# A change to a kernel

A Trainium2 kernel in raw Bass. Each change is traced through the code before it is run; then its result is given, and at the end why.

## The inputs

From the reference program:

~~~python
kernel_name = 'mk_gps_d2_gnn_r8_e9a270'
~~~

The reference program's inputs, by name, type and shape:

~~~text
x: float32 [1250, 512]
src: int32 [21250]
dst: int32 [21250]
L0_gnn_Wl1: float32 [512, 512]
L0_gnn_bl1: float32 [512]
L0_gnn_Wr1: float32 [512, 512]
L0_gnn_Wl2: float32 [512, 512]
L0_gnn_bl2: float32 [512]
L0_gnn_Wr2: float32 [512, 512]
L0_mix_Wq: float32 [512, 512]
L0_mix_Wk: float32 [512, 512]
L0_mix_Wv: float32 [512, 512]
L0_mix_W1: float32 [512, 512]
L0_mix_W2: float32 [512, 512]
L0_ffn_Wg: float32 [512, 8]
L0_ffn_bg: float32 [8]
L0_ffn_W1: float32 [8, 512, 256]
L0_ffn_b1: float32 [8, 256]
L0_ffn_W2: float32 [8, 256, 512]
L0_ffn_b2: float32 [8, 512]
L1_gnn_W1: float32 [512, 1024]
L1_gnn_b1: float32 [1024]
L1_gnn_W2: float32 [1024, 512]
L1_gnn_b2: float32 [512]
L1_mix_W_qk: float32 [1024, 512]
L1_ffn_ln_g: float32 [512]
L1_ffn_ln_b: float32 [512]
L1_ffn_Wq: float32 [512, 512]
L1_ffn_Wk: float32 [512, 512]
L1_ffn_Wv: float32 [512, 512]
L1_ffn_Wo: float32 [512, 512]
L1_ffn_qn_g: float32 [64]
L1_ffn_kn_g: float32 [64]
L1_ffn_gate_W: float32 [512, 8]
L1_ffn_gate_b: float32 [8]
L1_ffn_W1: float32 [8, 512, 256]
L1_ffn_b1: float32 [8, 256]
L1_ffn_W2: float32 [8, 256, 512]
L1_ffn_b2: float32 [8, 512]
~~~

## The kernel

This version passes the check below. Parts that the changes do not touch are left out, as marked.

~~~python
from contextlib import ExitStack
import concourse.bass as bass
from concourse import mybir
F32 = mybir.dt.float32
F32R = mybir.dt.float32r
BF16 = mybir.dt.bfloat16
F16 = mybir.dt.float16
I32 = mybir.dt.int32
ALU = mybir.AluOpType
ACT = mybir.ActivationFunctionType
AX_X = mybir.AxisListType.X
N = 1250
D = 512
TILE = 125
NT = N // TILE
# ... lines 16 to 23 left out
SETS, ST, SPAN = 34, 5, 48
# ... lines 25 to 32 left out
def build(nc, x, src, dst, L0_gnn_Wl1, L0_gnn_bl1, L0_gnn_Wr1, L0_gnn_Wl2, L0_gnn_bl2, L0_gnn_Wr2,
# ... lines 34 to 40 left out
    with ctx:
# ... lines 42 to 80 left out
        zero = at("zero", [128, 8], F32, m + 1088)
# ... lines 82 to 106 left out
        AT = at("AT", [125, NT, N], F32R, A0)
        AT32 = at("AT32", [125, NT, N], F32, A0)
# ... lines 109 to 111 left out
        setI = at("setI", [SETS, 125 * ST], I32, e0 + 2048)
        srcR = at("srcR", [85, 2, 125], F32, e0 + 7072)
        dstR = at("dstR", [85, 2, 125], F32, e0 + 8096)
        setR = at("setR", [SETS, 125 * ST], F32, e0 + 9120)
        srcF = at("srcF", [125, 170], F32, e0 + 14144)
        dstF = at("dstF", [125, 170], F32, e0 + 14848)
        gst = at("gst", [SETS, 8], F32, e0 + 15552)
        gD = at("gD", [SETS, 2 * SETS], F32, e0 + 11648)
        wB = at("wB", [125, 40], F32, e0 + 11936)
        rows = at("rows", [125, 2 * SETS + 8], F32, e0 + 12128)
        offs = at("offs", [125, SETS * ST], F32, e0 + 12448)
        tileno = at("tileno", [125, SETS * ST], F32, e0 + 13152)
        above = at("above", [125, SETS * ST, NT - 1], F32, e0 + 2048)
# ... lines 125 to 133 left out
        inTile = at("inTile", [125, SETS * ST], F32, M0)
        place_ = at("place", [125, SETS * ST], F32, M0 + 704)
# ... lines 136 to 161 left out
        before = at("before", [125, E, E], F32, r0 + 1664)
# ... lines 163 to 261 left out
        const_ready = sem("const_ready")
# ... lines 263 to 276 left out
        wt_out = [sem("wt_out0"), sem("wt_out1")]
# ... lines 278 to 286 left out
        at_zero = sem("at_zero")
# ... lines 288 to 356 left out
        for i in range(NT):
            if i + 1 < NT:
                plan_ring([("q", i + 1)])
            plan_ring(torch_after(i) + [("qt", i), ("mo", i)])
# ... lines 361 to 365 left out
        BESIDE = [("y1", i) for i in range(NT)] + [("r1", f, c) for f in range(FB) for c in range(3)]
        plan_ring(BESIDE, (4, 5, 6, 7))
        BY_DVE = [g for g in range(SETS) if g % 3 == 2]
# ... lines 369 to 373 left out
        def beside_after(g):
            n0, n1 = ((g + k) * (len(BESIDE) - 2) // SETS + 2 for k in (0, 1))
            return BESIDE[n0:n1]
# ... lines 377 to 397 left out
        X_LOADS = ["x", "xmix", "xr2", "xq", "xa3", "xm1"]
        X_STORES = ["xmix", "xn", "xm0", "xq", "xa3", "xm1"]
# ... lines 400 to 515 left out
        def completed(eng, key, later=0):
            b, n = place[key]
            eng.wait_ge(filled[b], later + n)
        def carried(eng, key, later=0):
            b, n = place[key]
            eng.wait_ge(drained[b], later + n)
# ... lines 522 to 525 left out
        def row(v, parts=TILE):
            return v.rearrange("(a n) -> a n", a=1).broadcast_to((parts, v.shape[0]))
# ... lines 528 to 543 left out
        def x_stored(eng, key):
            r, n = out_no[key]
            eng.wait_ge(x_out[r], 16 * n)
# ... lines 547 to 560 left out
        def _(sp):
# ... lines 562 to 585 left out
                    sp.dma_start(Wvp.lo32[:], natural(L0_mix_Wv)).then_inc(unit_in[1], 16)
                elif i == 4:
                    load_vectors()
                elif i == 5:
                    sp.dma_start(rawq[:], natural(L0_mix_Wq)).then_inc(rawq_in, 16)
            def load_raw(n):
                sp.dma_start(wraw[n % 2][:], natural(torch_w[names[n]])).then_inc(wraw_in[n % 2], 16)
            def store_transpose(n):
                for b in range(FB):
                    carried(sp, ("wt", names[n], b))
                if n + 2 < len(names):
                    load_raw(n + 2)
                sp.dma_start(natural(WT[names[n]]), wout[n % 2][:]).then_inc(wt_out[n % 2], 16)
            def load_edges():
                hv = lambda a: a.rearrange("(h p c) -> p h c", h=2, c=125)
                sp.dma_start(srcI[:], hv(src)).then_inc(idx_in, 16)
                sp.dma_start(dstI[:], hv(dst)).then_inc(idx_in, 16)
                sp.dma_start(setI[:], dst.rearrange("(g c) -> g c", g=SETS)).then_inc(idx_in, 16)
            def load_unit(name, view):
                region = unit_no[name][0]
                sp.dma_start((WA, WB)[region].lo32[:], view).then_inc(unit_in[region], 16)
            def expert_w1(region, W1, e):
                sp.dma_start(W1P[region].lo32[:], W1[bass.ds(e, 1)].rearrange("a (b p) n -> p (a b) n", p=128))\
                    .then_inc(w_in[region][0], 16)
            def expert_w2(region, W2, e):
                sp.dma_start(W2P[region].lo32[:], W2[bass.ds(e, 1)].rearrange("a (b p) n -> p (a b) n", p=128))\
                    .then_inc(w_in[region][1], 16)
            def expert_into(region, W1, W2, e):
                expert_w1(region, W1, e)
                expert_w2(region, W2, e)
            def load_transposed(name):
                n = names.index(name)
                sp.wait_ge(wt_out[n % 2], 16 * (n // 2 + 1))
                load_unit(name, natural(WT[name]))
            completed(sp, ("xt", 0, NT - 1))
            sp.wait_ge(ln_lo, NT)
            sp.dma_start(bl2B[:], row(L0_gnn_bl2)).then_inc(row_in, 16)
            for i in range(NT + 1):
                if i < NT:
                    if i >= 2:
                        sp.wait_ge(x_out[i % 2], 16 * (i // 2))
                    load_x(("xmix", i), xin, i)
                if i == 1:
                    completed(sp, ("cx", FB - 1))
                    load_raw(0)
                    load_raw(1)
                    load_edges()
                if i >= 1:
                    for _, name, ib in torch_after(i - 1):
                        if ib == FB - 1:
                            store_transpose(names.index(name))
                    carried(sp, ("mo", i - 1))
                    sp.dma_start(xav[i - 1], xt_[(i - 1) % 2][:]).then_inc(x_out[(i - 1) % 2], 16)
                    if i == 7:
                        load_transposed("Wl1")
                    if i == NT - 1:
# ... lines 642 to 647 stand in the diff
            def store_tile(stage, i, view, ring):
                r, n = out_no[(stage, i)]
                sp.dma_start(view[i], ring[r][:]).then_inc(x_out[r], 16)
            sp.wait_ge(ones_ready, 2)
            sp.dma_start(Xn[N:N + 1, :], zeros[0:1, :]).then_inc(moe_placed, 16)
            completed(sp, ("y1", NT - 1))
            load_transposed("Wl2")
            completed(sp, ("r1", FB - 1, 2))
            for i in (NT - 2, NT - 1):
                x_stored(sp, ("xmix", i))
            xap = xa.rearrange("(t p) d -> p t d", p=TILE)
            for r, part in enumerate(PARTS):
                t0, t1 = part[0], part[-1] + 1
                sp.dma_start(XR[:, t0:t1, :], xap[:, t0:t1, :]).then_inc(x_in[r], 16)
            sp.dma_start(WgP[0].lo32[:], natural(L0_ffn_Wg)).then_inc(moe_in[0], 16)
            sp.dma_start(bgB[0][:], row(L0_ffn_bg)).then_inc(moe_in[0], 16)
            sp.wait_ge(a1_ready, 3 * FB)
            load_transposed("Wr2")
            def stream(stage, before, src_, dst_, ring, computed, also=None):
                for i in range(NT - (WIDE if before in WIDE_STAGES else 2), NT):
                    x_stored(sp, (before, i))
                for i in range(WIDE - 1):
                    load_tile(stage, i, src_, ring)
                for i in range(NT):
                    computed(i)
                    store_tile(stage, i, dst_, ring)
                    if i + WIDE - 1 < NT:
                        if i >= 1:
                            x_stored(sp, (stage, i - 1))
                            if also:
                                also(i - 1)
                        load_tile(stage, i + WIDE - 1, src_, ring)
            completed(sp, ("r2", NT - 1))
            for e in range(E):
                sp.dma_start(W2all[:, e, :, :], natural(L0_ffn_W2[e])).then_inc(moe_placed, 16)
            xnv = Xn[0:N, :].rearrange("(t p) d -> t p d", p=TILE)
            for i in range(NT):
                r, n = out_no[("xn", i)]
                sp.wait_ge(ln_xnf, lnno[(1, i)] + 1)
                sp.dma_start(xnv[i], xnS[:, i, :]).then_inc(x_out[r], 16)
            def load_experts(s, W1, W2):
                with sp.Fori(0, PAIRS) as k:
                    completed(sp, ("hd", s, 1, 1, 2), k * 4)
                    for e in range(2):
                        expert_w1(1 - e, W1, k * 2 + (e + 2))
                    for e in range(2):
                        completed(sp, ("eo", s, e, NT - 1), k * 4)
                        expert_w2(1 - e, W2, k * 2 + (e + 2))
            def over_parts(v, w):
                return v.rearrange("(a e) n -> a (e n)", a=1).broadcast_to((128, w))
            completed(sp, ("a2", NT - 1))
            for e in range(E):
                sp.dma_start(W1all[:, e, :, :], natural(L0_ffn_W1[e])).then_inc(moe_placed, 16)
            sp.dma_start(B1all[:].rearrange("p e n -> p (e n)"), over_parts(L0_ffn_b1, E * HID)).then_inc(moe_placed, 16)
            carried(sp, ("a2", NT - 1))
# ... lines 703 to 716 left out
            for i in range(NT - WIDE, NT):
                x_stored(sp, ("xm0", i))
            for i in range(NT + 1):
                if i < NT:
                    if i >= 2:
                        x_stored(sp, ("xq", i - 2))
# ... lines 723 to 746 left out
            for i in range(NT - WIDE, NT):
                x_stored(sp, ("xa3", i))
# ... lines 749 to 753 left out
            expert_into(0, L1_ffn_W1, L1_ffn_W2, 1)
            for r, part in enumerate(PARTS):
                t0, t1 = part[0], part[-1] + 1
                sp.dma_start(X3[:, t0:t1, :], xfp[:, t0:t1, :]).then_inc(x_in[r], 16)
            load_experts(1, L1_ffn_W1, L1_ffn_W2)
            outv = out.rearrange("(t p) d -> t p d", p=TILE)
            for i in range(NT):
                r, n = out_no[("xm1", i)]
                carried(sp, ("eo", 1, 7, i))
                sp.dma_start(outv[i], X3[:, i, :]).then_inc(x_out[r], 16)
            for i in range(NT - WIDE, NT):
                x_stored(sp, ("xm1", i))
        @block.gpsimd
        def _(pool):
            steps = [0]
            def link(ins):
                steps[0] += 1
                ins.then_inc(pool_step, 1)
                pool.wait_ge(pool_step, steps[0])
            link(pool.memset(ident[:], 0.0))
            pool.affine_select(out=ident[:], in_=ident[:], compare_op=ALU.not_equal, fill=1.0, base=0,
                               pattern=[[-1, 128]], channel_multiplier=1).then_inc(const_ready, 1)
            pool.wait_ge(const_ready, 1)
            link(pool.memset(ones2[:], 1.0))
            link(pool.memset(zero[:], 0.0))
            link(pool.memset(causal[:], 0.0))
            link(pool.affine_select(out=causal[:], in_=causal[:], compare_op=ALU.is_ge, fill=-1e30, base=0,
                                    pattern=[[-1, 125]], channel_multiplier=1))
            link(pool.tensor_copy(identb[:], ident[:]))
            def rounded(pair):
                was = pair.lo32[:]
                none = zero[0:was.shape[0], 0:1].broadcast_to((was.shape[0], was.shape[1] * was.shape[2]))\
                    .rearrange("p (b n) -> p b n", b=was.shape[1])
                return pool.tensor_tensor(pair.hi[:], was, none, ALU.add)
            def split(name):
                region, landed_, _ = unit_no[name]
                pair = unit_pair(name)
                pool.wait_ge(unit_in[region], landed_)
                rounded(pair).then_inc(unit_hi, 1)
                pool.wait_ge(unit_hi, unit_no[name][2])
                pool.tensor_tensor(pair.lo[:], pair.lo32[:], pair.hi32[:], ALU.subtract).then_inc(unit_ready, 1)
            split("W1")
            split("Wv")
            completed(pool, ("c1", FB - 1))
            link(pool.iota(iota[:], pattern=[[1, N]], base=0, channel_multiplier=0,
                           allow_small_or_imprecise_dtypes=True))
            link(pool.iota(bW[:, 0:NT], pattern=[[WIN, NT]], base=0, channel_multiplier=0,
                           allow_small_or_imprecise_dtypes=True))
            link(pool.iota(iotaw[:], pattern=[[1, WIN]], base=0, channel_multiplier=0,
                           allow_small_or_imprecise_dtypes=True))
            link(pool.memset(bW[:, NT - 1:NT], float(LASTWIN)))
            for dst_, n_, step_, base_ in ((iotaP, NT * SPAN, 1, 0), (iotaT, TILE, 1, 0), (starts, NT - 1, TILE, TILE)):
                link(pool.iota(dst_[:], pattern=[[step_, n_]], base=base_, channel_multiplier=0,
                               allow_small_or_imprecise_dtypes=True))
            pool.memset(onesA[:], 1.0).then_inc(const_ready, 1)
# ... lines 809 to 815 stand in the diff
            pool.memset(zeros[:], 0.0).then_inc(ones_ready, 1)
            pool.wait_ge(edge_tiles, SETS * ST)
            for name in ("Wl2", "Wr2"):
                split(name)
            def split_gate_weights(s):
                pool.wait_ge(moe_in[s], 48)
                for n, pair in enumerate((WgP[s], b2P[s])):
                    rounded(pair).then_inc(wg_hi, 1)
                    pool.wait_ge(wg_hi, n + 1)
                    pool.tensor_tensor(pair.lo[:], pair.lo32[:], pair.hi32[:], ALU.subtract).then_inc(wg_ready, 1)
            def split_experts(s):
                def part(e, e_, m):
                    region = 1 - e % 2
                    pair = (W1P, W2P)[m][region]
                    pool.wait_ge(w_in[region][m], (e_ - e % 2) * 8 + 16)
                    rounded(pair).then_inc(w_hi[m], 1)
                    pool.wait_ge(w_hi[m], e_ + 1)
                    pool.tensor_tensor(pair.lo[:], pair.lo32[:], pair.hi32[:], ALU.subtract).then_inc(w_ready[m], 1)
                for e in range(2):
                    part(e, e, 0)
                    part(e, e, 1)
                with pool.Fori(0, PAIRS) as k:
                    for m in range(2):
                        for e in (2, 3):
                            part(e, k * 2 + e, m)
            completed(pool, ("r2", NT - 1))
            pool.iota(iota8[:], pattern=[[1, E]], base=0, channel_multiplier=0,
                      allow_small_or_imprecise_dtypes=True).then_inc(ones_ready, 1)
            link(pool.memset(onesF[:], 1.0))
            link(pool.memset(tri[:], 1.0))
            link(pool.affine_select(out=tri[:], in_=tri[:], compare_op=ALU.is_gt, fill=0.0, base=0,
                                    pattern=[[1, TILE]], channel_multiplier=-1))
            link(pool.memset(cumA[:, 0:PAD + 1, :], 0.0))
            link(pool.memset(cumB[:, 0:PAD, :], 0.0))
            link(pool.iota(iotaR[:], pattern=[[1, 128]], base=0, channel_multiplier=0,
                           allow_small_or_imprecise_dtypes=True))
            link(pool.iota(ids[:], pattern=[[TILE, NT]], base=-N, channel_multiplier=1,
                           allow_small_or_imprecise_dtypes=True))
            pool.iota(levels[:], pattern=[[1, 32]], base=0, channel_multiplier=0,
                      allow_small_or_imprecise_dtypes=True).then_inc(ones_ready, 1)
            pool.wait_ge(routed, 3)
            pool.wait_ge(moe_placed, 16)
            for i in range(NT - WIDE, NT):
                x_stored(pool, ("xn", i))
            for n in range(SLOTS):
                if n >= NXS:
                    completed(pool, ("xA", n - NXS))
                pool.indirect_dma_start(out=xs[n % NXS][:], out_offset=None, in_=Xn[:],
                                        in_offset=bass.IndirectOffsetOnAxis(ap=idx[:, n:n + 1], axis=0))\
                    .then_inc(rows_in[n % NXS], 16)
            def x_plus_acc(s, i):
                carried(pool, ("eo", s, 6, i))
                x_landed(pool, ("xm1", i))
                pool.tensor_tensor(X3[:, i, :], X3[:, i, :], acc[:, i, :], ALU.add).then_inc(x2_sum, 1)
            def row_taken(t):
# ... lines 871 to 893 left out
            for i in range(NT - WIDE, NT):
                x_stored(pool, ("xm0", i))
# ... lines 896 to 958 left out
            def split_wo(n):
                part, kb = wo_work[n]
                if part == "hi":
                    pool.wait_ge(wo_in, 16)
                    pool.tensor_tensor(Wo.hi[:, kb, :], Wo.lo32[:, kb, :], zero[:, 0:1].broadcast_to((128, D)),
# ... lines 964 to 980 left out
        def _(act):
            def hi(key, dst_, src_):
                completed(act, key)
                act_his.append(key)
                act.activation(dst_, src_, ACT.Copy).then_inc(hi_done, 1)
# ... lines 986 to 994 left out
            def work_hi(key):
# ... lines 996 to 998 left out
                elif key[0] == "mi":
                    b = key[1]
                    act.wait_ge(mi_sum, b + 1)
                    act.activation(MI.hi[:, b, :], MI.lo32[:, b, :], ACT.Copy).then_inc(mi_hi, 1)
# ... lines 1003 to 1005 left out
            for i in range(NT + 1):
                if i + 1 < NT:
                    ln_sqrt(0, i + 1)
                if i < NT:
                    act.wait_ge(ln_xnf, i + 1)
                    act.activation(xn.hi[:, i, :], xnf[i % 2][:], ACT.Copy).then_inc(ln_hi, 1)
# ... lines 1012 to 1014 left out
                        work_hi(key)
            def k_exp(b):
                act.wait_ge(k_max, b + 1)
                if b >= 2:
                    completed(act, ("kt", b - 2, 2))
                o_ = 8 * (b % 2)
                for c, (o, w) in enumerate(CH):
                    drain(act.activation(kT[b % 2][:, o:o + w], bank(("k", b, c))[:, 0:w], ACT.Exp,
                                         bias=cols[:, o_ + 3:o_ + 4],
                                         accum_out=cols[:, o_ + 4 + c:o_ + 5 + c]), ("k", b, c))
            def c1_turned(b):
                hi(("c1t", b), c1[b % 2].hi[:], bank(("c1t", b)).rearrange("p (c d) -> p c d", c=FB))
            def context_hi(b):
                carried(act, ("cx", b))
                act.activation(ctxp.hi[:, b, :], cxt[:], ACT.Copy).then_inc(cx_hi, 1)
            k_exp(0)
            for b in range(FB):
                if b > 0:
                    completed(act, ("c1", b - 1))
                for q in range(3):
                    n = min(4, NT - 4 * q)
                    key = ("kt", b, q)
                    hi(key, ek.hi[:, 4 * q:4 * q + n, :],
                       bank(key)[0:TILE, 0:128 * n].rearrange("p (t d) -> p t d", t=n))
                if b > 0:
                    c1_turned(b - 1)
                if b + 1 < FB:
                    k_exp(b + 1)
                if b > 0:
                    context_hi(b - 1)
                completed(act, ("c1", b))
                if b > 0:
                    completed(act, ("c1t", b - 1))
                drain(act.activation(c1f[:], bank(("c1", b)), ACT.Copy), ("c1", b))
            c1_turned(FB - 1)
            def q_exp(i):
                act.wait_ge(q_max, i + 1)
                if i >= 2:
                    completed(act, ("qt", i - 2))
                c = 16 + 4 * (i % 2)
                drain(act.activation(qe[i % 2][:], bank(("q", i))[0:TILE, :], ACT.Exp,
                                     bias=cols[0:TILE, c:c + 1], accum_out=cols[0:TILE, c + 1:c + 2]), ("q", i))
            q_exp(0)
            context_hi(FB - 1)
            for i in range(NT):
                if i + 1 < NT:
                    q_exp(i + 1)
                for key in torch_after(i):
                    _, name, ib = key
                    n = names.index(name)
                    completed(act, key)
                    if n >= 2 and ib == 0:
                        act.wait_ge(wt_out[n % 2], 16 * (n // 2))
                    drain(act.activation(wout[n % 2][:, ib, :], bank(key), ACT.Copy), key)
                if i >= 2:
# ... lines 1070 to 1085 stand in the diff
                    act.wait_ge(all_rel, w + 1)
                    with act.Fori(0, GROUPS) as g:
                        act.wait_ge(all_tiles, w * (GROUPS * GT) + g * GT + 1)
                        for t in range(GT):
                            ins = act.activation(ohd[0][:, t, :], iotaw[:], ACT.Square,
                                                 bias=rel[:, bass.ds(g * GT + t, 1)])
                        ins.then_inc(all_squared, 1)
                        act.wait_ge(all_squared, w * GROUPS + g + 1)
                        act.activation(ohd[0][:], ohd[0][:], ACT.Relu, bias=1.0, scale=-1.0).then_inc(all_dst, 1)
            def set_still(g):
                if g in BY_DVE:
                    return
                if g >= NSTILL:
                    act.wait_ge(edge_tiles, ST * (g - NSTILL + 1))
                n = g + 1 - sum(d < g for d in BY_DVE)
                s_ = still[g % NSTILL]
                for t in range(ST):
                    ins = act.activation(s_[:, t, :], iotaT[:], ACT.Square, scale=-1.0,
                                         bias=inTile[:, g * ST + t:g * ST + t + 1])
                ins.then_inc(still_squared, 1)
                act.wait_ge(still_squared, n)
                act.activation(s_[:], s_[:], ACT.Relu, bias=1.0, scale=-1.0).then_inc(still_by_act, 1)
            def pair_high():
                act.wait_ge(wr1_in, 16)
                act.activation(WB.hi[:], WB.lo32[:], ACT.Copy).then_inc(pair_hi, 1)
            def beside_out(key):
                if key[0] == "y1":
                    hi(key, y.hi[:, key[1], :], bank(key)[0:TILE, :])
                else:
                    _, f, c = key
                    o, w = CH[c]
                    completed(act, key)
                    drain(act.activation(hT.lo32[:, f, o:o + w], bank(key)[:, 0:w], ACT.Identity,
# ... lines 1119 to 1124 stand in the diff
                if g == 2:
                    pair_high()
                for key in BESIDE[:2] if g == 0 else beside_after(g - 1):
                    beside_out(key)
            act.wait_ge(deg_ready, 1)
            act.activation(dinc[:], dinc[:], ACT.Sqrt).then_inc(deg_root, 1)
            act.wait_ge(ones_ready, 1)
            act.wait_ge(moe_placed, 16)
            act.wait_ge(still_by_act, SETS - len(BY_DVE))
            n = 0
            for f in range(FB):
                for c, (o, w) in enumerate(CH):
                    n += 1
                    act.wait_ge(a1_sum, n)
                    act.activation(hT.hi[:, f, o:o + w], hT.lo32[:, f, o:o + w], ACT.Relu).then_inc(a1_hi, 1)
            act.wait_ge(deg_ready, 2)
            act.activation(CNTB[:], CNTB[:], ACT.Sqrt).then_inc(deg_root, 1)
            for i in range(NT):
                hi(("y2", i), y.hi[:, i, :], bank(("y2", i))[0:TILE, :])
            ln_sqrt(1, 0)
            for i in range(NT):
                if i + 1 < NT:
                    ln_sqrt(1, i + 1)
                key = ("xt", 1, i)
                completed(act, key)
                if i >= 2:
                    act.wait_ge(lg_tiles, i - 1)
                drain(act.activation(xT1[i % 2][:], bank(key)[:, 0:FB * TILE].rearrange("p (b n) -> p b n", b=FB),
                                     ACT.Copy), key)
            def gate_exp(s):
                act.wait_ge(lg_less, s + 1)
                act.activation(ex[s][:], lgt[s][:], ACT.Exp).then_inc(lg_exp, 1)
            def acc_starts(s):
                for c, (o, w) in enumerate(CH):
                    hi(("gt", s, c), gT[s].hi[:, o:o + w], bank(("gt", s, c))[0:E, 0:w])
                for i in range(NT):
                    key = ("ac", s, i)
                    completed(act, key)
                    drain(act.activation(acc[:, i, :], bank(key)[0:TILE, :], ACT.Copy), key)
            def hidden(s, e, e_, later, func):
                act.wait_ge(bias_placed, e_ + 1)
                for f in range(2):
                    if f == 1 and e == 0:
                        gate_exp(s)
                    for c, (o, w) in enumerate(CH):
                        key = ("hd", s, e, f, c)
                        completed(act, key, later)
                        b_ = BIAS + 2 * (e % 2) + f
                        drain(act.activation(hE[e % 2].lo32[:, f, o:o + w], bank(key)[:, 0:w], func,
                                             bias=cols[:, b_:b_ + 1]), key)
            def hiddens(s, func):
                hidden(s, 0, 0, 0, func)
                acc_starts(s)
                with act.Fori(0, PAIRS) as k:
                    hidden(s, 1, k * 2 + 1, k * 4, func)
# ... lines 1180 to 1182 left out
            for n in range(SLOTS + 3):
                if n < SLOTS:
# ... lines 1185 to 1188 left out
                    drain(act.activation(xsT[n % 2][:], bank(key).rearrange("p (b n) -> p b n", b=FB), ACT.Copy), key)
# ... lines 1190 to 1197 left out
            def qk_high(b):
                if b == 0:
                    act.wait_ge(unit_in[1], unit_no["Wqk1"][1])
                act.activation(WB.hi[:, b, :], WB.lo32[:, b, :], ACT.Copy).then_inc(pair_hi, 1)
            ln_sqrt(2, 0)
            for i in range(NT + 1):
                if i >= 1:
                    ln_T_hi(2, i - 1, xnT)
                if i < NT:
                    act.wait_ge(ln_xnf, lnno[(2, i)] + 1)
                    act.activation(xn2.hi[:, i, :], xnm[i % 2][:], ACT.Copy).then_inc(ln_hi, 1)
# ... lines 1209 to 1213 left out
            for i in range(NT):
# ... lines 1215 to 1219 left out
                act.activation(kp[i % 2].hi[:], kx[i % 3][:], ACT.Copy).then_inc(k_hi, 1)
# ... lines 1221 to 1227 left out
            def q_his(g, f):
                carried(act, ("q2", g, f))
                act.activation(q2[g % 2].hi[:, f, :], q2[g % 2].lo32[:, f, :], ACT.Copy).then_inc(q_hi, 1)
            for g in range(NQ):
# ... lines 1232 to 1236 left out
                for i in (2 * g, 2 * g + 1):
                    act.wait_ge(xs_scaled, i + 1)
                    act.activation(xn2.hi[:, i, :], xn2.lo32[:, i, :], ACT.Copy).then_inc(xs_hi, 1)
            for n, (f, c) in enumerate(HX):
                o, w = CH[c]
                carried(act, ("z", f, c))
                act.activation(zT.hi[:, f, o:o + w], zT.lo32[:, f, o:o + w], ACT.Copy).then_inc(z_hi, 1)
            x_stored(act, ("xq", NT - 2))
            x_stored(act, ("xq", NT - 1))
            for hf in range(2):
                for f, c in HX:
# ... lines 1248 to 1254 left out
                    act.activation(h1T.hi[:, f, o:o + w], h1T.lo32[:, f, o:o + w], ACT.Copy).then_inc(h1_hi, 1)
                for i in range(NT):
                    key = ("yy", hf, i)
                    if hf == 0:
                        completed(act, key)
                        drain(act.activation(y3.lo32[:, i, :], bank(key)[0:TILE, :], ACT.Copy,
                                             scale=dinc[:, i:i + 1]), key)
                    else:
                        carried(act, key)
                        act.activation(y3.hi[:, i, :], y3.lo32[:, i, :], ACT.Copy).then_inc(y3_hi, 1)
            def gained(i):
# ... lines 1266 to 1274 left out
                act.activation(hxT.hi[:, :, sl], hxT.lo32[:, :, sl], ACT.Copy).then_inc(hx_hi, 1)
            def v_out(i):
                completed(act, ("pv", i))
                drain(act.activation(V32[:, i, :], bank(("pv", i))[0:TILE, :], ACT.Copy), ("pv", i))
# ... lines 1279 to 1307 left out
            for n, (s, w, i) in enumerate(UNIT_TILES):
# ... lines 1309 to 1316 left out
                act.activation(dst_[up, even, sl], t_[up], ACT.Copy, scale=g_[up])
                act_his.append(key)
                act.activation(dst_[down, odd, sl], t_[down], ACT.Copy, scale=g_[down]).then_inc(hi_done, 1)
                if n + 2 < len(UNIT_TILES):
                    roots(UNIT_TILES[n + 2][0], UNIT_TILES[n + 2][2])
                if w == "k":
                    act.wait_ge(hi_done, len(act_his))
                    act.activation(KA[down, even, sl], KA32[up, even, sl], ACT.Copy)
                    act.activation(KA[up, odd, sl], KA32[down, odd, sl], ACT.Copy).then_inc(k_twice, 1)
# ... lines 1326 to 1331 left out
            def sums(n):
# ... lines 1333 to 1338 left out
                act.activation(SUM[up, 0:w], bank(("ov", b, c, 0))[down, 0:w], ACT.Copy)
                act.activation(SUM[down, 0:w], bank(("ov", b, c, 1))[up, 0:w], ACT.Copy).then_inc(sums_out, 1)
            def out_hi(n):
# ... lines 1342 to 1345 left out
                act.activation(OT[:, b, 0, o:o + w], OT32[:, b, 1, o:o + w], ACT.Copy).then_inc(ot_hi, 1)
            def tops(n):
# ... lines 1348 to 1354 left out
                act.activation(QX[n % 2][DH:DH + 1, 0, 0:w], bank(key)[0:1, 0:w], ACT.Copy)
                drain(act.activation(QX[n % 2][0:1, 1, 0:w], bank(key)[32:33, 0:w], ACT.Copy), key)
# ... lines 1357 to 1377 left out
        def _(dve):
# ... lines 1379 to 1494 left out
            def edge_rows():
# ... lines 1496 to 1501 left out
                for a in range(2):
                    dve.tensor_scalar(gD[:, a * SETS:(a + 1) * SETS], ident[0:SETS, 0:SETS], gst[:, a:a + 1],
                                      None, ALU.mult).then_inc(idx_f, 1)
            def edge_windows():
# ... lines 1506 to 1509 left out
                drain(dve.tensor_copy(rows[:, 0:2 * SETS], bank(("wv",))[0:TILE, 0:2 * SETS]), ("wv",))
                carried(dve, ("wv",))
                least, most = rows[:, 0:SETS], rows[:, SETS:2 * SETS]
                link(dve.tensor_scalar(wB[:, 0:SETS], least, float(LASTSPAN), None, ALU.min))
                link(dve.tensor_copy(wins[0:1, 0:SETS], wB[0:1, 0:SETS]))
                link(dve.tensor_tensor(most, most, wB[:, 0:SETS], ALU.subtract))
                link(dve.tensor_reduce(rows[:, 2 * SETS:2 * SETS + 1], most, AX_X, ALU.max))
                link(dve.tensor_scalar(flags[0:1, 20:21], rows[0:1, 2 * SETS:2 * SETS + 1], float(SPAN - 1), None,
                                       ALU.is_le))
                def per_edge(a, n, axis):
                    return a.rearrange("p (t a) -> p t a" if axis else "p (a t) -> p a t", a=1).broadcast_to((TILE, *n))
                link(dve.tensor_tensor(above[:], per_edge(srcF[:], (SETS * ST, NT - 1), 1),
                                       per_edge(starts[:], (SETS * ST, NT - 1), 0), ALU.is_ge))
# ... lines 1523 to 1525 left out
                link(dve.tensor_tensor(offs[:].rearrange("p (g t) -> p g t", g=SETS),
                                       dstF[:].rearrange("p (g t) -> p g t", g=SETS),
                                       per_edge(wB[:, 0:SETS], (SETS, ST), 1), ALU.subtract))
                dve.scalar_tensor_tensor(out=place_[:], in0=tileno[:], scalar=float(SPAN), in1=offs[:],
                                         op0=ALU.mult, op1=ALU.add).then_inc(edge_ready, 1)
            q_maxs(0)
            context(FB - 1)
            q_norms(0)
            dve.wait_ge(row_in, 16)
            for i in range(NT):
                if i + 1 < NT:
                    q_maxs(i + 1)
                lo(("qt", i), qT[i % 2].lo[:], bank(("qt", i))[:, 0:FB * TILE].rearrange("p (b n) -> p b n", b=FB),
                   qT[i % 2].hi32[:])
                if i + 1 < NT:
                    q_norms(i + 1)
                x_landed(dve, ("xmix", i))
                xr = xt_[i % 2]
                link(dve.tensor_tensor(xr[:], xr[:], bl2B[:], ALU.add))
                completed(dve, ("mo", i))
                drain(dve.tensor_tensor(xr[:], xr[:], bank(("mo", i))[0:TILE, :], ALU.add), ("mo", i))
                if i == PREP - 1:
                    edge_rows()
                if i == PREP + 1:
                    edge_windows()
            dve.wait_ge(wt_out[0], 16 * 3)
            dve.wait_ge(edge_ready, 1)
            completed(dve, ("mo", NT - 1))
            dve.memset(AT[:, 4:7, :].bitcast(F32), 0.0).then_inc(at_zero, 1)
            dve.memset(cols[:, 37:38], 0.0).then_inc(all_tiles, 1)
            dve.memset(cols[:, 36:37], 0.0).then_inc(all_taken, 1)
            fit = dve.value_load(flags[0:1, 20:21], min_val=0, max_val=1)
            def onehot_src(t, r):
                return dve.tensor_scalar(ohs[r][:], iota[:], srcF[:, bass.ds(t, 1)], None, ALU.is_equal)
            def window(g):
                return dve.value_load(wins[0:1, g:g + 1], min_val=0, max_val=LASTSPAN)
            def set_still(g):
                if g in BY_DVE:
                    if g >= NSTILL:
                        dve.wait_ge(edge_tiles, ST * (g - NSTILL + 1))
                    dve.tensor_tensor(still[g % NSTILL][:],
                                      iotaT[:].rearrange("p (a n) -> p a n", a=1).broadcast_to((TILE, ST, TILE)),
                                      inTile[:, g * ST:(g + 1) * ST].rearrange("p (t a) -> p t a", a=1)
                                      .broadcast_to((TILE, ST, TILE)), ALU.is_equal).then_inc(still_by_dve, 1)
            def pair_low():
                dve.wait_ge(pair_hi, 1)
                dve.tensor_tensor(WB.lo[:], WB.lo32[:], WB.hi32[:], ALU.subtract).then_inc(pair_lo, 1)
            def set_places(g):
                for t in range(g * ST, (g + 1) * ST):
                    if t >= NMOVE:
                        dve.wait_ge(edge_tiles, t - NMOVE + 1)
                    dve.tensor_scalar(move[t % NMOVE][:], iotaP[:], place_[:, t:t + 1], None, ALU.is_equal)\
                        .then_inc(move_ready, 1)
            def add_set(g, w):
                dve.wait_ge(edge_tiles, ST * (g + 1))
# ... lines 1581 to 1587 stand in the diff
                    .then_inc(set_added, 1)
            def y1_lo(i):
                lo(("y1", i), y.lo[:, i, :], bank(("y1", i))[0:TILE, :], y.hi32[:, i, :])
            los_before = len(dve_los)
            with dve.If(fit == 1):
                for g in range(SETS + BEHIND):
                    if g >= BEHIND:
                        w = window(g - BEHIND)
                    if g < SETS:
                        set_still(g)
                        set_places(g)
                    if g == 5:
# ... lines 1600 to 1612 stand in the diff
                            dve.wait_ge(all_tiles, w * (GROUPS * GT) + g * GT + (t + 1))
                            onehot_src(g * GT + t, 0).then_inc(all_src, 1)
                    dve.wait_ge(all_tiles, w * (GROUPS * GT) + (GROUPS * GT + 1))
                    dve.tensor_copy(AT32[:, :, bass.ds(w * WIN, WIN)],
                                    PS[0:TILE, 0:3, :].rearrange("p b (j w) -> p (b j) w", w=WIN)[:, 0:NT, :])\
                        .then_inc(all_taken, 1)
                with dve.Fori(0, GROUPS) as g:
                    for t in range(GT):
                        dve.wait_ge(all_tiles, g * GT + (t + 1 + (NT - 1) * GROUPS * GT))
                        onehot_src(g * GT + t, 0).then_inc(all_src, 1)
                dve.wait_ge(all_tiles, NT * GROUPS * GT + 1)
                dve.wait_ge(all_taken, NT)
                dve.tensor_copy(AT32[:, :, LASTWIN:N],
                                PS[0:TILE, 0:3, :].rearrange("p b (j w) -> p (b j) w", w=WIN)[:, 0:NT, :])\
                    .then_inc(all_taken, 1)
                pair_low()
                for i in range(NT):
                    y1_lo(i)
            dve.wait_ge(still_by_act, SETS - len(BY_DVE))
            for c, (o, w) in enumerate(CH):
                completed(dve, ("cb", c))
                drain(dve.tensor_copy(CNTB[:, o:o + w], bank(("cb", c))[:, 0:w]), ("cb", c))
            completed(dve, ("cc",))
            cc = bank(("cc",))[0:TILE, 0:NT]
            link(dve.tensor_scalar(dinc[:], cc, 1.0, None, ALU.add))
            drain(dve.tensor_scalar(invc[:], cc, 1.0, None, ALU.max), ("cc",))
            carried(dve, ("cc",))
            link(dve.reciprocal(invc[:], invc[:]))
            dve.reciprocal(dinc[:], dinc[:]).then_inc(deg_ready, 1)
            completed(dve, ("r1", FB - 1, 2))
            link(dve.tensor_scalar(INVB[:], CNTB[:], 1.0, None, ALU.max))
            link(dve.reciprocal(INVB[:], INVB[:]))
            n = 0
            for f in range(FB):
                for c, (o, w) in enumerate(CH):
                    key = ("a1", f, c)
                    n += 1
                    t = sc[n % 2][:, 0:w]
                    completed(dve, key)
                    drain(dve.tensor_tensor(t, bank(key)[:, 0:w], INVB[:, o:o + w], ALU.mult), key)
                    carried(dve, key)
                    carried(dve, ("r1", f, c))
                    R = hT.lo32[:, f, o:o + w]
                    dve.tensor_tensor(R, R, t, ALU.add).then_inc(a1_sum, 1)
                    dve.wait_ge(a1_hi, n)
                    dve.scalar_tensor_tensor(out=hT.lo[:, f, o:o + w], in0=R, scalar=0.0,
                                             in1=hT.hi32[:, f, o:o + w], op0=ALU.max, op1=ALU.subtract)\
                        .then_inc(a1_ready, 1)
            link(dve.tensor_scalar(CNTB[:], CNTB[:], 1.0, None, ALU.add))
            dve.reciprocal(CNTB[:], CNTB[:]).then_inc(deg_ready, 1)
            for i in range(NT):
                lo(("y2", i), y.lo[:, i, :], bank(("y2", i))[0:TILE, :], y.hi32[:, i, :])
            for i in range(NT):
                x_landed(dve, ("xr2", i))
                completed(dve, ("r2", i))
# ... lines 1668 to 1683 left out
            def over(a):
                return a.rearrange("p (t a) -> p t a", a=1).broadcast_to((TILE, NT, E))
            def logits_less_max(s):
# ... lines 1687 to 1696 left out
                bg_ = bgB[s][:].rearrange("p (a e) -> p a e", a=1).broadcast_to((TILE, NT, E))
# ... lines 1698 to 1748 left out
            io_ = iota8[:].rearrange("p (a e) -> p a e", a=1).broadcast_to((TILE, NT, E))
# ... lines 1750 to 1753 left out
            def spread(a, shape, axis):
                return a.rearrange("p (a n) -> p a n" if axis == 1 else "p (n a) -> p n a", a=1)\
                    .broadcast_to((TILE, *shape))
# ... lines 1757 to 1799 left out
            with dve.If(fit == 1):
                for j in range(NT):
                    sl = slice(j * TILE, (j + 1) * TILE)
                    ins = dve.tensor_tensor(AT[:, j, sl], AT[:, j, sl].bitcast(F32), ident[0:TILE, 0:TILE], ALU.add)
                ins.then_inc(self_loops, 1)
            with dve.Else():
                for j in range(NT):
                    sl = slice(j * TILE, (j + 1) * TILE)
                    ins = dve.tensor_tensor(AT32[:, j, sl], AT32[:, j, sl], ident[0:TILE, 0:TILE], ALU.add)
# ... lines 1809 to 1863 left out
            for i in range(NT - WIDE, NT):
                x_stored(dve, ("xm0", i))
# ... lines 1866 to 1992 left out
            def unit_norm(s, w, i):
# ... lines 1994 to 2001 left out
                drain(dve.tensor_tensor(unit[i % 2][:].rearrange("p (h d) -> p h d", h=HEADS),
                                        bank(("p" + w, i))[0:TILE, :].rearrange("p (h d) -> p h d", h=HEADS),
                                        r.rearrange("p (h a) -> p h a", a=1).broadcast_to((TILE, HEADS, DH)),
# ... lines 2005 to 2109 left out
        def _(pe):
# ... lines 2111 to 2165 left out
            pe.wait_ge(const_ready, 1)
# ... lines 2167 to 2211 left out
            def edge_columns():
                pe.wait_ge(idx_f, 4)
                pe.wait_ge(const_ready, 2)
# ... lines 2215 to 2220 left out
                done(pe.matmul(o[0:TILE, 0:2 * SETS], onesA[0:SETS, 0:TILE], gD[:], start=True, stop=True), ("wv",))
# ... lines 2222 to 2227 left out
            for i in range(NT):
# ... lines 2229 to 2240 left out
                o = opened(("mo", i))[0:TILE, :]
# ... lines 2242 to 2248 left out
                done(ins, ("mo", i))
# ... lines 2250 to 2289 left out
            with pe.If(fit == 1):
                for key in BESIDE[:2]:
                    beside(key)
                for g in range(SETS):
                    set_counts(g)
                    for key in beside_after(g):
                        beside(key)
                pe.wait_ge(set_added, SETS)
                pe.wait_ge(ones_ready, 1)
                in_degrees(AT, onesR)
            with pe.Else():
# ... lines 2301 to 2312 left out
                in_degrees(AT32, onesA)
                for key in BESIDE:
# ... lines 2315 to 2321 left out
            def counts_moving(key, p, f, c, fast_):
                o, w = CH[c]
                out_ = opened(key)[:, 0:w]
                for j in range(NT):
                    if fast_:
                        a = AT[:, j, o:o + w]
                        pe.matmul(out_, p.hi[:, j, blk(f)], a, start=(j == 0), stop=False)
                        ins = pe.matmul(out_, p.lo[:, j, blk(f)], a, start=False, stop=(j == NT - 1))
                    else:
                        a = AT32[:, j, o:o + w]
# ... lines 2332 to 2334 left out
            def counts_still(key, p, i, fast_):
                out_ = opened(key)[0:TILE, :]
                for j in range(NT):
                    if fast_:
                        a = AT[:, j, blk(i, TILE)]
                        pe.matmul(out_, a, p.hi[:, j, :], start=(j == 0), stop=False)
                        ins = pe.matmul(out_, a, p.lo[:, j, :], start=False, stop=(j == NT - 1))
                    else:
                        a = AT32[:, j, blk(i, TILE)]
# ... lines 2344 to 2691 left out
~~~

## The check

Each version is built for the chip and then run in the instruction-level simulator with its race detector on. The run must end, and the outputs must be finite and agree with the reference within bounds. A version can fail by a data race, a semaphore race, a deadlock, NaN or inf, wrong values, a read of memory that it has not written, or a refusal by the build. The simulator fills memory that was never written with NaN and refuses most reads of bytes that still belong to an earlier tile.

## Change 1, to the kernel above

~~~diff
--- before.py
+++ after.py
@@ -642,6 +642,10 @@
                         completed(sp, ("q", NT - 1))
                         sp.wait_ge(wt_out[1], 16)
                         sp.dma_start(WB.lo32[:], natural(WT["Wr1"])).then_inc(wr1_in, 16)
+            completed(sp, ("mo", NT - 1))
+            sp.wait_ge(const_ready, 3)
+            sp.dma_start(AT[:, 0:3, :].bitcast(F32), AT[:, 7:NT, :].bitcast(F32)).then_inc(at_zero, 16)
+            sp.dma_start(AT[:, 3:4, :].bitcast(F32), AT[:, 7:8, :].bitcast(F32)).then_inc(at_zero, 16)
             def load_tile(stage, i, view, ring):
                 r, n = x_no[(stage, i)]
                 sp.dma_start(ring[r][:], view[i]).then_inc(x_in[r], 16)
@@ -809,7 +813,7 @@
             completed(pool, ("cx", FB - 1))
             carried(pool, ("cx", FB - 1))
             pool.wait_ge(cx_ready, FB)
-            pool.memset(AT[:, 7:NT, :].bitcast(F32), 0.0).then_inc(at_zero, 1)
+            pool.memset(AT[:, 7:NT, :].bitcast(F32), 0.0).then_inc(const_ready, 1)
             split("Wl1")
             completed(pool, ("mo", NT - 1))
             pool.memset(onesR[:].bitcast(F32), 1.0).then_inc(ones_ready, 1)
@@ -1070,16 +1074,11 @@
                     completed(act, ("mo", i - 2))
                 hi(("qt", i), qT[i % 2].hi[:], bank(("qt", i))[:, 0:FB * TILE].rearrange("p (b n) -> p b n", b=FB))
             completed(act, ("mo", NT - 1))
-            act.activation(AT[:, 0:4, :], zero[0:TILE, 0:1].broadcast_to((TILE, 4 * N))
-                           .rearrange("p (j n) -> p j n", j=4), ACT.Copy).then_inc(at_zero, 1)
-            act.wait_ge(wt_out[0], 16 * 3)
-            act.wait_ge(wt_out[1], 16 * 3)
-            carried(act, ("mo", NT - 1))
-            for i in (NT - 2, NT - 1):
-                x_stored(act, ("xmix", i))
             act.wait_ge(edge_ready, 1)
             fit = act.value_load(flags[0:1, 20:21], min_val=0, max_val=1)
             with act.If(fit == 0):
+                act.wait_ge(wt_out[0], 16 * 3)
+                act.wait_ge(wt_out[1], 16 * 3)
                 with act.Fori(0, NT) as w:
                     act.activation(rel[:], dstF[:], ACT.Identity, bias=bW[:, bass.ds(w, 1)], scale=-1.0)\
                         .then_inc(all_rel, 1)
@@ -1119,6 +1118,11 @@
                                          bias=ccol[:, COL["bl1"] + f:COL["bl1"] + f + 1]), key)
             set_still(0)
             set_still(1)
+            act.wait_ge(wt_out[0], 16 * 3)
+            act.wait_ge(wt_out[1], 16 * 3)
+            carried(act, ("mo", NT - 1))
+            for i in (NT - 2, NT - 1):
+                x_stored(act, ("xmix", i))
             for g in range(SETS + 1):
                 if g + 2 < SETS:
                     set_still(g + 2)
@@ -1581,7 +1585,7 @@
                 if g > 0:
                     dve.wait_ge(set_added, g)
                 else:
-                    dve.wait_ge(at_zero, 3)
+                    dve.wait_ge(at_zero, 33)
                 a = AT[:, :, bass.ds(w, SPAN)]
                 dve.tensor_tensor(a, a.bitcast(F32),
                                   PS[0:TILE, g % 4, 0:NT * SPAN].rearrange("p (j w) -> p j w", w=SPAN), ALU.add)\
@@ -1600,13 +1604,13 @@
                         pair_low()
                     if g >= BEHIND:
                         add_set(g - BEHIND, w)
-                    for key in BESIDE[:2] if g == 0 else beside_after(g - 1) if g <= SETS else []:
+                    for key in BESIDE[:2] if g == 1 else beside_after(g - 2) if g >= 2 else []:
                         if key[0] == "y1":
                             y1_lo(key[1])
             del dve_los[los_before:]
             with dve.Else():
                 dve.memset(cols[:, 39:40], 0.0).then_inc(edge_tiles, SETS * ST)
-                dve.wait_ge(at_zero, 3)
+                dve.wait_ge(at_zero, 33)
                 with dve.Fori(0, NT - 1) as w:
                     with dve.Fori(0, GROUPS) as g:
                         for t in range(GT):
~~~

### Trace

1. The hunks in order.
 - SP, after its mix loop: wait for `("mo", NT - 1)` and `const_ready` 3, then two DMAs. `AT[:, 7:NT]` goes to `AT[:, 0:3]` and `AT[:, 7:8]` to `AT[:, 3:4]`, each adding 16 to `at_zero`.
 - Pool: the memset of `AT[:, 7:NT]` now increments `const_ready` instead of `at_zero`.
 - ACT: the zeroing of `AT[:, 0:4]` is gone. The `wt_out` waits move into the `fit == 0` branch. `carried(mo)` and `x_stored(xmix)` leave this place.
 - ACT: the five removed waits stand after `set_still(0)` and `set_still(1)`.
 - DVE `add_set`: the wait goes from `at_zero` 3 to 33.
 - DVE set loop: the `y1_lo` calls lag one more iteration.
 - DVE Else: the wait goes from 3 to 33.

2. Shapes and legality of the copies. `AT` is [125, 10, 1250] of 4-byte elements. Slices 7:10 and 0:3 both hold 3 x 1250 = 3750 elements per partition, 15000 B. Slices 7:8 and 3:4 both hold 1250. Source and destination are disjoint, both are in SBUF, and both are bitcast to F32, so there is no cast. Dim 0 is the partition on each side. With the memset of 4:7 on DVE and 7:10 on Pool, tiles 0..9 are all covered.

3. Are the source zeros written before the copy reads them? `const_ready` gets 1 from `affine_select`, 1 from `pool.memset(onesA...)` and 1 from the AT memset, so 3 requires the AT memset. Each increment is attached to its producing Pool instruction. The visible increments add up to exactly 3; the omitted lines might hold another, which cannot be examined.

4. Can the third increment disturb `pe.wait_ge(const_ready, 2)`? Both later increments come from the Pool queue, the `onesA` memset first. Between them Pool waits for `("cx", FB - 1)` and `cx_ready`. The Trainium skill (GPSIMD engine reference) warns that consecutive Pool instructions are not a barrier between its cores. Each semaphore increment here still marks completion of its whole instruction, and the strict FIFO keeps the order of the increments. PE at 2 therefore has `onesA`.

5. `at_zero` totals. DVE memset 1, first DMA 16, second DMA 16: 33. Could 33 be met with something missing? No, it is the total. The Trainium skill (DMA page) warns that two DMAs sharing a semaphore can satisfy an intermediate value early; no intermediate value is waited on here. That page also says to dedicate a DMA semaphore, have it 0 at first DMA use and wait for multiples of 16. Here the DVE +1 may land before the first DMA is issued, and 33 is not a multiple of 16. That leaves some risk from that page's rule, though arithmetically nothing can be miscounted.

6. Who may still use `AT[:, 0:4]` when SP writes it? The old ACT write stood behind `completed(act, ("mo", NT - 1))` and ACT's own earlier program. SP has the same `completed`. Does SP also inherit ACT's history? ACT's last loop trip ends with `hi(("qt", 9), ...)`, and the `mo` product of tile 9 consumes that `qT.hi`. PE's completion of mo 9 therefore follows ACT's earlier work, including what ACT had waited on. The PE wait itself is in left-out lines, but the data dependence requires it.

7. Buffers guarded only by the removed waits (`wout`, `xt_`) cannot lie in 0:4: the old zeroing came before those waits. The same holds for `srcF` and `dstF`, which the old write did not protect either. SP's last `xav` store from `xt_` is therefore not disturbed.

8. Does anyone touch AT while the DMA is in flight? The source 7:10 is modified only by `add_set(0)` or the Else copies, both behind 33. PE reads AT after `set_added` has reached 34, hence after DVE's wait. Later `add_set(g)` calls are behind `add_set(0)` on DVE with `set_added` waits.

9. Deadlock through SP? `const_ready` 3 needs Pool to pass cx completion, carry and `cx_ready`, all before the q/mo phase ends. SP's load of `Wl1` at i = 7 is already issued, and Pool's `split("Wl1")` comes after the memset. Up to its `ones_ready` increments Pool does not need SP's new code. SP's next work (`ones_ready` 2) needs only Pool, which needs mo 9. No cycle.

10. ACT `set_still(0)` and `set_still(1)` now run before `wt_out[0]`, `wt_out[1]`, the mo drain and the xmix stores. Could `still[0]` or `still[1]` overlap `wout` or `xt_`? Their addresses are left out. DVE writes its first `move` tiles behind `wt_out[0]` 48, `edge_ready` and mo 9, not behind `wt_out[1]` 48 or `x_stored`. That suggests the `move` tiles lie clear of those buffers, but it does not prove it for `still[0]` and `still[1]`. `inTile` is covered by `edge_ready`, and still completion feeds `still_by_act` as before.

11. Of the other ACT writes that stood behind those waits, `pair_high`, `y.hi` and `hT.lo32` in `beside_out` come after the moved waits: the loop `for g in range(SETS + 1)` starts below them. In the `fit == 0` branch only the `wt_out` waits remain before `rel` and `ohd[0]`. A missing `x_stored` would matter only if those overlap `xt_` and that branch runs. Both facts are unprinted.

12. DVE lag. `len(BESIDE)` = 10 + 12 = 22, so `beside_after(g)` = [g*20//34+2 : (g+1)*20//34+2]. New schedule: g = 1 handles keys 0 and 1, g = 2 handles `beside_after(0)` = [2:2], g = 3 handles [2:3]. y1 ends at index 9, with (g+1)*20//34+2 reaching 10 at g = 13, so DVE takes it at 15. Does the loop run that far? It runs past 34. Larger arguments give [22:22] or more, which is empty. No y1 key is lost or repeated.

13. Can the lag block PE? Ring banks 4..7: key 4 needs key 0 drained. Key 4 appears in `beside_after(5)`, since 6*20//34+2 = 5. PE gets there after `set_counts(5)`, which needs the places DVE makes at g = 5; key 0 was drained at g = 1. In the middle, key 9 (PE g = 13) needs key 5, in `beside_after(6)` by 7*20//34+2 = 6, drained at DVE g = 8. Again DVE is earlier. For its part DVE at g waits for PE only through set g-2 and the first two tiles of set g-1, and for ACT's trip g-1. ACT's `set_still(g+1)` there needs edge tiles of older sets only. The r1 keys are drained by ACT alone. No cycle.

14. ACT's moved `x_stored(xmix)` waits depend on stores SP issues before its new DMAs, and `carried(mo 9)` on DVE's loop before its sets. Both finish without ACT's stills, so they cannot stall.

15. Weighing. No printed line gives a certain failure. Riskiest new access: SP's DMA write of `AT[:, 0:4]`, closed on entry by `completed(sp, ("mo", NT - 1))` and `sp.wait_ge(const_ready, 3)` and on exit by `dve.wait_ge(at_zero, 33)`. Remaining doubts, in order: a race of the early `still[0]`/`still[1]` writes with unprinted neighbours, then the mixed use of `at_zero`. The forecast is a pass.

Verdict before the run: it passes the check (chance of passing: 76 in 100).

### Result

The version passed the check. It also gave the right result on a Trainium2 chip.

## Why change 1 passed

A near version read memory that it had not written, or went out of bounds:

~~~text
RuntimeError: Attempt to read data for sbuf tensor AT32_124 (id: 81) accessed memory that's potentially conflicting with
  - AT_123 (line 43, 
~~~

From that version to this one:

~~~diff
--- before.py
+++ after.py
@@ -645,6 +645,6 @@
             completed(sp, ("mo", NT - 1))
             sp.wait_ge(const_ready, 3)
-            sp.dma_start(AT32[:, 0:3, :], AT32[:, 7:NT, :]).then_inc(at_zero, 16)
-            sp.dma_start(AT32[:, 3:4, :], AT32[:, 7:8, :]).then_inc(at_zero, 16)
+            sp.dma_start(AT[:, 0:3, :].bitcast(F32), AT[:, 7:NT, :].bitcast(F32)).then_inc(at_zero, 16)
+            sp.dma_start(AT[:, 3:4, :].bitcast(F32), AT[:, 7:8, :].bitcast(F32)).then_inc(at_zero, 16)
             def load_tile(stage, i, view, ring):
                 r, n = x_no[(stage, i)]
~~~

The change moves the zeroing of `AT[:, 0:4]` from ACT to two SP DMAs that read bytes Pool has just cleared. `AT` and `AT32` are two tensors declared over the same bytes (`A0`), and Pool writes the zeros as `AT[:, 7:NT, :].bitcast(F32)`. The near version read them as `AT32[:, 7:NT, :]` and `AT32[:, 7:8, :]`. Its message names exactly that pair: a read of `AT32_124` whose memory is "potentially conflicting with" `AT_123`. So the rule, taken from the message, is that the simulator tracks ownership by tensor name: bytes last written as `AT` may not be read as `AT32`. The reads spelled `AT[...].bitcast(F32)` keep the writer's name and move the same float32 bytes without a cast. On timing, `sp.wait_ge(const_ready, 3)` holds the copies until the Pool memset is complete, `completed(sp, ("mo", NT - 1))` takes over the wait that preceded the ACT write, and `dve.wait_ge(at_zero, 33)` is the full sum 1 + 16 + 16, so no partial DMA count can release `add_set`. The near version kept both SP waits, so its refusal concerns the name and not the order. A chip has no tensor names; the near version's chip run is not shown.

The trace in hindsight. The forecast was right. Steps 3 and 5 carry the timing: three `const_ready` increments and 33 = 1 + 16 + 16. Step 2 saw that the copies are bitcast but drew only dtype legality from it; that `AT32` aliases the same bytes, and that the name read must be the name written, was never tested, so the near version's fault was not closed. Step 13 says "key 9 (PE g = 13) needs key 5"; with four banks and the same modulus, 9 - 4 = 5 holds, and 14*20//34+2 = 10 puts key 9 at g = 13. Steps 6 and 10 leaned on left-out lines and layout; the result settles them for the simulator, and the correct chip run shows no harm there.

To carry over. When a change adds a read of bytes that two tensor names alias, check that the read uses the name under which they were last written, besides checking the semaphore that orders it.
